# A change to a kernel

A Trainium2 kernel in raw Bass. Each change is traced through the code before it is run; then its result is given, and at the end why.

## The inputs

From the reference program:

~~~python
kernel_name = 'mk_seq_preln_d1_jaxref_r4_aff5db'
_drawn_inputs = setup_inputs
def setup_inputs(seed: int=0):
    np.random.seed(seed)
    _w = jnp.asarray
    def _L0_attn_setup():
        import jax, jax.numpy as jnp
        import numpy as np
        WINDOW = 16
        B, S, E, H = (2, 512, 256, 16)
        HD = E // H
        def _blocked_mask(seq_len: int) -> jnp.ndarray:
            i = jnp.arange(seq_len)[:, None]
            j = jnp.arange(seq_len)[None, :]
            return (j <= i) & (j >= i - WINDOW)
        key = jax.random.key(seed)
        k1, k2, k3, k4, k5, k6 = jax.random.split(key, 6)
        input_embeddings = jax.random.normal(k1, (B, S, E), dtype=jnp.float32)
        token_ids = jax.random.randint(k2, (B, S), 0, 8000, dtype=jnp.int64)
        in_proj_weight = jax.random.normal(k3, (3 * E, E), dtype=jnp.float32) * 0.02
        in_proj_bias = jax.random.normal(k4, (3 * E,), dtype=jnp.float32) * 0.02
        out_proj_weight = jax.random.normal(k5, (E, E), dtype=jnp.float32) * 0.02
        out_proj_bias = jax.random.normal(k6, (E,), dtype=jnp.float32) * 0.02
        return {'input_embeddings': input_embeddings, 'token_ids': token_ids, 'in_proj_weight': in_proj_weight, 'in_proj_bias': in_proj_bias, 'out_proj_weight': out_proj_weight, 'out_proj_bias': out_proj_bias}
    _L0_attn_in = _L0_attn_setup()
    def _L0_ffn_setup():
        import jax, jax.numpy as jnp
        import numpy as np
        D_MODEL = 256
        key = jax.random.key(seed)
        k_x, k_w, k_a1, k_a2 = jax.random.split(key, 4)
        x = jax.random.normal(k_x, (4, 512, D_MODEL), dtype=jnp.float32)
        weight = jax.random.normal(k_w, (D_MODEL, D_MODEL), dtype=jnp.float32) * 0.02
        aux_weight1 = jax.random.normal(k_a1, (D_MODEL, D_MODEL), dtype=jnp.float32) * 0.02
        aux_weight2 = jax.random.normal(k_a2, (D_MODEL, D_MODEL), dtype=jnp.float32) * 0.02
        bias = jnp.zeros((D_MODEL,), dtype=jnp.float32)
        return {'x': x, 'weight': weight, 'aux_weight1': aux_weight1, 'aux_weight2': aux_weight2, 'bias': bias}
    _L0_ffn_in = _L0_ffn_setup()
    _d = {'L0_attn_input_embeddings': _L0_attn_in['input_embeddings'], 'L0_attn_token_ids': _L0_attn_in['token_ids'], 'L0_attn_in_proj_weight': _L0_attn_in['in_proj_weight'], 'L0_attn_in_proj_bias': _L0_attn_in['in_proj_bias'], 'L0_attn_out_proj_weight': _L0_attn_in['out_proj_weight'], 'L0_attn_out_proj_bias': _L0_attn_in['out_proj_bias'], 'L0_ffn_weight': _L0_ffn_in['weight'], 'L0_ffn_aux_weight1': _L0_ffn_in['aux_weight1'], 'L0_ffn_aux_weight2': _L0_ffn_in['aux_weight2'], 'L0_ffn_bias': _L0_ffn_in['bias']}
    _x0 = _d['L0_attn_input_embeddings']
    _d['L0_attn_input_embeddings'] = jax.random.normal(jax.random.fold_in(jax.random.key(seed), 1), (4, 2048, 256), dtype=_x0.dtype)
    del _x0
    return _d
def setup_inputs(seed=0):
    import zlib
    import numpy as np
    out = dict(_drawn_inputs(seed))
    spreads = {'L0_ffn_bias': (0.0, 2.0)}
    factors = {'L0_attn_in_proj_weight': 8.0,
     'L0_attn_in_proj_bias': 8.0,
     'L0_attn_out_proj_weight': 8.0,
     'L0_attn_out_proj_bias': 12.593,
     'L0_ffn_weight': 8.0,
     'L0_ffn_aux_weight1': 8.0,
     'L0_ffn_aux_weight2': 8.0}
    for name, (base, spread) in spreads.items():
        noise = np.random.default_rng([zlib.crc32(name.encode()), seed]).standard_normal(out[name].shape)
        drawn = base * np.exp(spread * noise) if base else spread * noise
        out[name] = jnp.asarray(drawn.astype(out[name].dtype))
    for name, factor in factors.items():
        out[name] = (out[name] * factor).astype(out[name].dtype)
    return out
~~~

## The kernel

This version passes the check below. Parts that the changes do not touch are left out, as marked.

~~~python
from contextlib import ExitStack
import concourse.bass as bass
from concourse import mybir
F32 = mybir.dt.float32
BF16 = mybir.dt.bfloat16
F16 = mybir.dt.float16
I32 = mybir.dt.int32
ALU = mybir.AluOpType
ACT = mybir.ActivationFunctionType
AX = mybir.AxisListType
P = 128
BATCH, SEQ, EMB, HEADS = 4, 2048, 256, 16
HD = EMB // HEADS
WINDOW = 16
EPS = 1e-5
CHUNK = 512
CPB = SEQ // CHUNK
NCH = BATCH * CPB
TPC = CHUNK // P
HALVES = EMB // P
KBS = SEQ // P
HG = 4
PAIRS = BATCH * HALVES
PARTS = 3
Q_ROWS = (0, 0, 1, 0, 2, 1)
K_ROWS = (0, 1, 0, 2, 0, 1)
DOT = len(Q_ROWS) * HD
CONTRACT = DOT + PARTS
FAST_Q = (0, 0, 1)
FAST_K = (0, 1, 0)
FAST_DOT = len(FAST_Q) * HD
FAST_ROWS = FAST_DOT + 1
HALF_P = P // 2
GROUP_F = HG * HD
SCALE_UP = 1024.0
# ... lines 36 to 41 stand in the diff
MARGIN = 1.02
NEG = -3.0e38
def carry(eng, passed):
    eng.sem_inc(passed, 1)
def bass_preln_layer(nc, x, w_qkv_t, b_qk, b_v, w_o_t, b_o, w1_t, a1_t, a2, b_f, out):
    qk_full = nc.dram_tensor("qk_full", (PAIRS, 2, P, SEQ), F32, kind="Internal").ap()
    q_parts = nc.dram_tensor("q_parts", (PAIRS, 2, P, SEQ), F16, kind="Internal").ap()
    k_parts = nc.dram_tensor("k_parts", (PAIRS, 2, P, SEQ), F16, kind="Internal").ap()
    guards = nc.dram_tensor("guards", (PAIRS, HEADS // HALVES, SEQ), F16, kind="Internal").ap()
    q_exact = nc.dram_tensor("q_exact", (PAIRS, PARTS, P, SEQ), BF16, kind="Internal").ap()
    k_exact = nc.dram_tensor("k_exact", (PAIRS, PARTS, P, SEQ), BF16, kind="Internal").ap()
    row_guards = nc.dram_tensor("row_guards", (PAIRS, PARTS, HEADS // HALVES, SEQ), BF16, kind="Internal").ap()
    v_ones = nc.dram_tensor("v_ones", (PAIRS, 2, P, KBS, HG * 2 * HD), F32, kind="Internal").ap()
    context = nc.dram_tensor("context", (PAIRS, P, SEQ), F32, kind="Internal").ap()
    with ExitStack() as ctx:
        def sb(name, shape, dt=F32):
            return ctx.enter_context(nc.sbuf_tensor(name, shape, dt))
        keep = {
            "ident": sb("ident", [P, P]),
            "w_o": sb("w_o", [P, HALVES, EMB]),
            "w_ffn": sb("w_ffn", [P, HALVES, EMB]),
            "bias_o": sb("bias_o", [P, EMB]),
            "bias_f": sb("bias_f", [P, EMB]),
# ... lines 65 to 70 stand in the diff
            "guard_out": ctx.enter_context(nc.semaphore("guard_out")),
        }
        heads = {
            "qs": sb("qs", [P, 2, HG // 2, SEQ], F16),
            "ks": sb("ks", [P, 2, HG // 2, SEQ], F16),
            "vs": sb("vs", [P, 2, KBS, HG, 2 * HD]),
            "loaded": [ctx.enter_context(nc.semaphore(f"first_loaded{par}")) for par in range(2)],
        }
        project(nc, keep, heads, x, w_qkv_t, b_qk, b_v, w_o_t, b_o, w1_t, a1_t, a2, b_f,
                qk_full, q_parts, k_parts, guards, v_ones)
        attend(nc, keep, heads, q_parts, k_parts, guards, v_ones, context)
        general(nc, keep, keep["flag"], qk_full, q_exact, k_exact, row_guards, v_ones, context)
        finish(nc, keep, x, context, out)
def load_heads(sp, heads, n, par, loaded, q_parts, k_parts, guards, v_ones, stages=range(3)):
    def src(parts_dram, part, e):
        return parts_dram[bass.ds(n, 1), part, par * GROUP_F:(par + 1) * GROUP_F].rearrange(
            "o (u e d) t -> e d (o u) t", e=2, d=HD)[e]
    for e in range(2):
        for r in range(len(FAST_Q)):
            rows = slice(e * HALF_P + r * HD, e * HALF_P + (r + 1) * HD)
            if 0 in stages:
                sp.dma_start(heads["qs"][rows, par], src(q_parts, FAST_Q[r], e)).then_inc(loaded, 16)
            if 1 in stages:
                sp.dma_start(heads["ks"][rows, par], src(k_parts, FAST_K[r], e)).then_inc(loaded, 16)
        if 2 in stages:
            row = e * HALF_P + FAST_DOT
# ... lines 97 to 101 left out
def project(nc, keep, heads, x, w_qkv_t, b_qk, b_v, w_o_t, b_o, w1_t, a1_t, a2, b_f,
            qk_full, q_parts, k_parts, guards, v_ones):
    with ExitStack() as ctx:
        def sb(name, shape, dt=F32):
            return ctx.enter_context(nc.sbuf_tensor(name, shape, dt))
        def bank(name, shape):
            return ctx.enter_context(nc.psum_tensor(name, shape, F32))
        def sem(name):
            return ctx.enter_context(nc.semaphore(name))
        ident = keep["ident"]
# ... lines 112 to 118 left out
        head_of = sb("head_of", [P, HALVES, HEADS], BF16)
# ... lines 120 to 130 left out
        qk_sq = sb("qk_sq", [HEADS, 2, CPB])
        qk_max = sb("qk_max", [HEADS, 2])
        half_power = sb("half_power", [HEADS, 1])
        product = sb("product", [HEADS, 1])
        bound = sb("bound", [HEADS, 1])
        shift = sb("shift", [HEADS, 1])
        zeros = sb("zeros", [HEADS, SEQ], F16)
        guard = keep["guard"]
# ... lines 139 to 142 left out
        passed = sem("passed")
        ffn_in = sem("ffn_in")
        bias_qk_in = sem("bias_qk_in")
        w_qkv_in = sem("w_qkv_in")
        rest_in = sem("rest_in")
        consts = sem("consts")
        ones_set = sem("ones_set")
        cleared = sem("cleared")
        a12_ready = sem("a12_ready")
        a12_copied = sem("a12_copied")
        x_in = [sem("x_in0"), sem("x_in1")]
        stats_step = sem("stats_step")
        stats_done = sem("stats_done")
        eps_added = sem("eps_added")
        rstd_done = sem("rstd_done")
        xn_done = sem("xn_done")
        turned = sem("turned")
        turn_copied = sem("turn_copied")
        qk_ready = sem("qk_ready")
        qk_copied = sem("qk_copied")
        squared = sem("squared")
        q_bias_scaled = sem("q_bias_scaled")
        high_done = sem("high_done")
        low_done = sem("low_done")
        v_ready = sem("v_ready")
        v_copied = sem("v_copied")
        norms_ready = sem("norms_ready")
# ... lines 170 to 175 stand in the diff
        parts_out = [sem("parts_out0"), sem("parts_out1")]
        v_out = [sem("v_out0"), sem("v_out1")]
        guard_out = keep["guard_out"]
        x_tiles = x.rearrange("(c t p) e -> c p t e", t=TPC, p=P)
        block = ctx.enter_context(nc.Block())
        def over_chunks(eng, step):
            step(0, 0, 0, True)
            with eng.Fori(0, BATCH - 1) as b:
                for cc in range(1, CPB):
                    step(b * CPB + cc, b, cc, True)
                step((b + 1) * CPB, b + 1, 0, True)
            for cc in range(1, CPB):
                step((BATCH - 1) * CPB + cc, BATCH - 1, cc, cc < CPB - 1)
        def first_chunk(b, cc):
            return isinstance(b, int) and b == 0 and cc == 0
        def uses(b, cc):
            return b * (CPB // 2) + cc // 2
        @block.sync
        def _(sp):
            sp.dma_start(xin[:, 0], x_tiles[0]).then_inc(x_in[0], 16)
            for dst, src in ((a1t, a1_t), (a2s, a2), (w1t, w1_t)):
                sp.dma_start(dst[:], src.rearrange("(h p) n -> p h n", p=P)).then_inc(ffn_in, 16)
            sp.dma_start(bias_qk[:], b_qk).then_inc(bias_qk_in, 16)
            sp.dma_start(w_qkv[:], w_qkv_t.rearrange("(h p) n -> p h n", p=P)).then_inc(w_qkv_in, 16)
            sp.dma_start(xin[:, 1], x_tiles[1]).then_inc(x_in[1], 16)
            sp.dma_start(keep["w_o"][:], w_o_t.rearrange("(h p) n -> p h n", p=P)).then_inc(rest_in, 16)
            for dst, src in ((bias_v, b_v), (keep["bias_o"], b_o), (keep["bias_f"], b_f)):
                sp.dma_start(dst[:], src.partition_broadcast(P)).then_inc(rest_in, 16)
            def store_guard(b):
                sp.wait_ge(guard_done, b + 1)
                carry(sp, passed)
# ... lines 207 to 209 left out
            def store(c, b, cc, more):
                par = cc % 2
                last_two = isinstance(b, int) and cc >= CPB - 2
                if not last_two:
                    sp.wait_ge(xn_done, c + 1)
                    carry(sp, passed)
# ... lines 216 to 219 left out
                if isinstance(b, int) and b == BATCH - 1:
# ... lines 221 to 227 left out
                for j in range(4):
                    sp.wait_ge(low_done, c * 4 + j + 1 + 4)
                    carry(sp, passed)
# ... lines 231 to 237 left out
                carry(sp, passed)
# ... lines 239 to 242 left out
                    store_guard(b - 1)
            over_chunks(sp, store)
            store_guard(BATCH - 1)
            for par in range(2):
                sp.wait_ge(parts_out[par], NCH // 2 * 128)
                sp.wait_ge(v_out[par], NCH // 2 * 16)
        @block.gpsimd
        def _(pool):
            pool.memset(ident[:], 0.0).then_inc(consts, 1)
            pool.memset(head_of[:], 1.0).then_inc(consts, 1)
            pool.memset(keep["minus_half"][:], -0.5).then_inc(consts, 1)
            pool.memset(keep["eps"][:], EPS).then_inc(consts, 1)
            pool.wait_ge(consts, 4)
            pool.affine_select(out=ident[:], in_=ident[:], compare_op=ALU.not_equal, fill=1.0, base=0,
                               pattern=[[-1, P]], channel_multiplier=1).then_inc(consts, 1)
            pool.affine_select(out=head_of[:], in_=head_of[:], compare_op=ALU.is_ge, fill=0.0, base=0,
                               pattern=[[P, HALVES], [-HD, HEADS]], channel_multiplier=1).then_inc(consts, 1)
            pool.wait_ge(consts, 6)
            pool.affine_select(out=head_of[:], in_=head_of[:], compare_op=ALU.is_ge, fill=0.0, base=HD - 1,
                               pattern=[[-P, HALVES], [HD, HEADS]], channel_multiplier=-1).then_inc(consts, 1)
            pool.wait_ge(consts, 7)
            def rsqrt(c):
                pool.wait_ge(stats_done, c + 1)
                pool.tensor_tensor(var_eps[:], mean_var[:, :, 1], keep["eps"][:], ALU.add).then_inc(eps_added, 1)
                pool.wait_ge(eps_added, c + 1)
                pool.tensor_tensor(rstd[:], var_eps[:], keep["minus_half"][:], ALU.pow).then_inc(rstd_done, 1)
            def guard_of(b):
# ... lines 270 to 275 stand in the diff
                pool.tensor_scalar(shift[:], bound[:], -MARGIN * GUARD_Q, HEADROOM * GUARD_Q, ALU.mult,
                                   ALU.add).then_inc(shift_done, 1)
            def clear(piece):
                if piece == 0:
                    pool.memset(vaug[:], 1.0).then_inc(cleared, 1)
                    pool.wait_ge(cleared, 1)
                    pool.memset(zeros[:], 0.0).then_inc(cleared, 1)
                    pool.memset(half_power[:], 0.5).then_inc(cleared, 1)
                    pool.wait_ge(cleared, 3)
                par, unit, e = piece // 4, piece // 2 % 2, piece % 2
                pool.memset(heads["ks"][e * HALF_P + 32:(e + 1) * HALF_P, par, unit], GUARD_K).then_inc(ones_set, 1)
                pool.wait_ge(ones_set, piece + 1)
            for c in range(NCH):
                rsqrt(c)
                pool.wait_ge(rstd_done, c + 1)
                if c < 8:
                    clear(c)
                if c and c % CPB == 0:
                    guard_of(c // CPB - 1)
            guard_of(BATCH - 1)
        @block.vector
        def _(dve):
            dve.sem_inc(low_done, 4)
            dve.sem_inc(v_copied, TPC)
            def normalise_a(c, b, cc):
                par = cc % 2
                dve.wait_ge(x_in[par], uses(b, cc) * 16 + 16)
                for t in range(TPC):
                    dve.bn_stats(stats[:, t], xin[:, par, t]).then_inc(stats_step, 1)
                dve.wait_ge(stats_step, c * TPC + TPC)
                carry(dve, passed)
                for t in range(TPC):
                    last = dve.bn_aggr(mean_var[:, t], stats[:, t])
                last.then_inc(stats_done, 1)
            def normalise_b(c, b, cc):
                par = cc % 2
                dve.wait_ge(stats_done, c + 1)
                dve.wait_ge(rstd_done, c + 1)
# ... lines 314 to 329 left out
            def step(c, b, cc, more):
                par = cc % 2
                dve.wait_ge(parts_out[par], uses(b, cc) * 128)
                dve.wait_ge(v_out[par], uses(b, cc) * 16)
                nb, ncc = (b, cc + 1) if cc < CPB - 1 else (b + 1, 0)
                if more:
                    normalise_a(c + 1, nb, ncc)
                split(c, b, cc, 0)
                if more:
                    normalise_b(c + 1, nb, ncc)
                for j in range(1, 4):
                    split(c, b, cc, j)
                for t in range(TPC):
                    dve.wait_ge(v_ready, c * TPC + 2 * (t // 2) + 2)
                    dve.tensor_tensor(
                        vaug[:, par, :, t, :, 0:HD],
                        ps_v[:, t].rearrange("p (g h d) -> p g h d", g=HALVES * 2, h=HG),
                        bias_v[:].rearrange("p (g h d) -> p g h d", g=HALVES * 2, h=HG),
                        ALU.add).then_inc(v_copied, 1)
                if cc == 0 and not first_chunk(b, cc):
                    write_guard(b - 1)
                dve.wait_ge(norms_ready, c + 1)
                if cc == 0 and not first_chunk(b, cc):
                    dve.wait_ge(max_done, 2 * b)
                    carry(dve, passed)
                for w in range(2):
                    dve.tensor_reduce(qk_sq[:, w, cc:cc + 1], ps_norm[32 * w:32 * w + HEADS], AX.X,
# ... lines 357 to 363 stand in the diff
            dve.wait_ge(consts, 4)
            normalise_b(0, 0, 0)
            for half in range(HALVES):
                dve.wait_ge(a12_ready, HALVES)
                dve.tensor_copy(a12[:, half], ps_v[:, half]).then_inc(a12_copied, 1)
            for half in range(HALVES):
                dve.wait_ge(a12_ready, 2 * HALVES)
                dve.tensor_copy(keep["w_ffn"][:, half], ps_v[:, 2 + half]).then_inc(a12_copied, 1)
            dve.wait_ge(cleared, 3)
            dve.wait_ge(rest_in, 4 * 16)
            over_chunks(dve, step)
            write_guard(BATCH - 1)
        @block.scalar
        def _(act):
            act.sem_inc(squared, 4)
            act.wait_ge(bias_qk_in, 16)
            act.activation(bias_qk[:, 0:HALVES], bias_qk[:, 0:HALVES], ACT.Copy, scale=HD ** -0.5).then_inc(q_bias_scaled, 1)
            act.wait_ge(q_bias_scaled, 1)
            def copy_turned(c, cc):
                for half in range(HALVES):
                    act.wait_ge(turned, c * 2 + half + 1)
                    act.activation(xt[:, cc % 2, half], ps_turn[half][:], ACT.Identity).then_inc(turn_copied, 1)
            def step(c, b, cc, more):
                par = cc % 2
                act.wait_ge(parts_out[par], uses(b, cc) * 128)
                for j in range(4):
                    scale = HD ** -0.5 if j < HALVES else 1.0
                    act.wait_ge(qk_ready, c * 4 + j + 1)
                    act.wait_ge(low_done, c * 4 + j + 1)
                    act.activation(qk_f[:, par, j], ps_qk[:, j], ACT.Identity, bias=bias_qk[:, j:j + 1],
                                   scale=scale).then_inc(qk_copied, 1)
                    act.wait_ge(norms_ready, c)
                    act.activation(squares[:, j], ps_qk[:, j], ACT.Square, bias=bias_qk[:, j:j + 1],
                                   scale=scale).then_inc(squared, 1)
                if more:
                    copy_turned(c + 1, cc + 1)
            copy_turned(0, 0)
            over_chunks(act, step)
        @block.tensor
        def _(pe):
            def turn(c, half):
                carry(pe, passed)
# ... lines 406 to 424 left out
            def step(c, b, cc, more):
# ... lines 426 to 443 left out
                                         start=(k == 0), stop=(k == HALVES - 1))
                    last.then_inc(v_ready, 1)
                pe.wait_ge(squared, c * 4 + 4 + 4)
                if more:
                    pe.wait_ge(turn_copied, c * 2 + 4)
                for j in range(4):
                    at = 32 * (j // 2)
                    last = pe.matmul(ps_norm[at:at + HEADS], head_of[:, j % 2], squares[:, j],
                                     start=(j % 2 == 0), stop=(j % 2 == 1))
                last.then_inc(norms_ready, 1)
            over_chunks(pe, step)
def attend(nc, keep, heads, q_parts, k_parts, guards, v_ones, context):
    with ExitStack() as ctx:
        def sb(name, shape, dt=F32):
            return ctx.enter_context(nc.sbuf_tensor(name, shape, dt))
        def sem(name):
            return ctx.enter_context(nc.semaphore(name))
        RING = 32
        SBANKS = 6
        qs, ks, vs = heads["qs"], heads["ks"], heads["vs"]
        probs = sb("probs", [P, RING, CHUNK])
        allowed = sb("allowed", [P, BAND])
        sums = sb("sums", [P, CHUNK])
        inverse = sb("inverse", [P, CHUNK])
        ctx_t = sb("ctx_t", [P, 2, CHUNK])
        sums_fine = sb("sums_fine", [P, CHUNK])
# ... lines 470 to 480 stand in the diff
        TILES = 2 * CPB * KBS * HG
        EXPS = TILES // 2
        UNITS = TILES // HG
        STEPS = 2 * CPB
        SPARE = RING // HG
        def masked_units():
            found = {}
            for s in range(STEPS):
                qc = s % CPB
                for kb in range(KBS):
                    at = kb * P - qc * CHUNK
                    lo, hi = max(at, 0), min(at + BAND, CHUNK)
                    if lo < hi:
                        found[s * KBS + kb] = (lo, hi - lo, lo - at)
            return found
        MASKED = masked_units()
        MASKS = 2 * len(MASKED)
        class Run:
            def __init__(self, tag, loaded):
                self.loaded = loaded
                self.scored = sem(f"{tag}_scored")
                self.exped = sem(f"{tag}_exped")
                self.masked = sem(f"{tag}_masked")
                self.summed = sem(f"{tag}_summed")
                self.out_free = sem(f"{tag}_out_free")
                self.shuffled = sem(f"{tag}_shuffled")
# ... lines 507 to 523 left out
        def run_sync(sp, r):
            load(sp, 0, 1, r.loaded[1])
            sp.wait_ge(keep["guard_out"], BATCH * 32)
            def body(n, more):
                for par in range(2):
                    for qc in range(CPB):
                        s = par * CPB + qc
                        sp.wait_ge(r.checked, n * STEPS + s + 1)
                        carry(sp, passed)
# ... lines 533 to 538 left out
                    if more:
                        sp.wait_ge(r.summed, n * UNITS + (par + 1) * UNITS // 2 + SPARE)
                        carry(sp, passed)
# ... lines 542 to 545 left out
        def run_tensor(pe, r):
            def score(n, u):
# ... lines 548 to 551 left out
                for unit in range(HG // 2):
                    e = u * (HG // 2) + unit
                    done = bank_user(e)
                    if not (done <= 0 and isinstance(n, int) and n == 0):
                        pe.wait_ge(r.exped, n * EXPS + done)
# ... lines 557 to 561 left out
            def weigh(n, u):
# ... lines 563 to 566 left out
                pe.wait_ge(r.exped, n * EXPS + 2 * u + 2)
# ... lines 568 to 573 left out
            def body(n, more):
                for u in range(UNITS):
                    if u + 2 < UNITS:
                        score(n, u + 2)
                    elif more:
                        score(n + 1, u + 2 - UNITS)
# ... lines 580 to 583 left out
        def run_scalar(act, r):
            with act.Fori(0, PAIRS) as n:
                for e in range(EXPS):
                    act.wait_ge(r.scored, n * EXPS + e + 1)
                    act.wait_ge(r.summed, n * UNITS + (2 * e) // HG + 1)
                    a, b = 2 * bank_pair(e) * CHUNK, 2 * e % RING * CHUNK
                    act.activation(prob_ring[:, b:b + 2 * CHUNK], tile_ring[:, a:a + 2 * CHUNK],
                                   ACT.Exp, scale=1.0 / (SCALE_UP * SCALE_UP)).then_inc(r.exped, 1)
        def run_vector(dve, r):
            dve.sem_inc(r.summed, SPARE)
            dve.memset(sums_fine[:], 1.0).then_inc(r.out_free, 2)
            dve.wait_ge(r.out_free, 2)
            def evacuate(n, s):
                dve.wait_ge(r.summed, n * UNITS + (s + 1) * KBS + SPARE)
                dve.wait_ge(r.checked, n * STEPS + s)
                carry(dve, passed)
# ... lines 600 to 607 left out
                dve.scalar_tensor_tensor(out=sums_fine[:], in0=sums[:], scalar=LEAST_SUM, in1=sums_fine[:],
                                         op0=ALU.is_ge, op1=ALU.mult).then_inc(r.checked, 1)
            def mask(n, u):
                lo, cols, at = MASKED[u]
                for e in (2 * u, 2 * u + 1):
                    dve.wait_ge(r.exped, n * EXPS + e + 1)
# ... lines 614 to 617 left out
            def body(n, more):
                for u in range(EARLY, UNITS):
                    if u in MASKED:
                        mask(n, u)
                    s, kb = divmod(u, KBS)
                    if s and kb == EVACUATE_AT[s % CPB]:
                        evacuate(n, s - 1)
                for u in range(EARLY):
                    if more and u in MASKED:
                        mask(n + 1, u)
                evacuate(n, STEPS - 1)
            for u in range(EARLY):
                if u in MASKED:
                    mask(0, u)
            over_pairs(dve, body)
        block = ctx.enter_context(nc.Block())
        @block.sync
        def _(sp):
            run_sync(sp, first)
        @block.gpsimd
        def _(pool):
            pool.memset(allowed[:], 0.0).then_inc(consts, 1)
            pool.wait_ge(consts, 1)
            pool.affine_select(out=allowed[:], in_=allowed[:], compare_op=ALU.is_ge, fill=1.0, base=0,
                               pattern=[[1, BAND]], channel_multiplier=-1).then_inc(consts, 1)
            pool.wait_ge(consts, 2)
            pool.affine_select(out=allowed[:], in_=allowed[:], compare_op=ALU.is_ge, fill=1.0, base=WINDOW,
# ... lines 645 to 651 stand in the diff
            run_tensor(pe, first)
        @block.scalar
        def _(act):
            run_scalar(act, first)
        @block.vector
        def _(dve):
            dve.wait_ge(consts, 4)
            run_vector(dve, first)
            dve.wait_ge(first.checked, PAIRS * STEPS)
# ... lines 661 to 666 stand in the diff
    with ExitStack() as ctx:
        def sb(name, shape, dt=F32):
            return ctx.enter_context(nc.sbuf_tensor(name, shape, dt))
        def sem(name):
            return ctx.enter_context(nc.semaphore(name))
        whole = sb("g_whole", [P, SEQ])
        rest = sb("g_rest", [P, SEQ])
        pieces = sb("g_pieces", [P, PARTS, SEQ], BF16)
        qs = sb("g_qs", [CONTRACT, HG, SEQ], BF16)
        ks = sb("g_ks", [CONTRACT, HG, SEQ], BF16)
        vs = sb("g_vs", [P, KBS, HG, 2 * HD])
        probs = sb("g_probs", [P, HG, CHUNK])
        ident_bf = sb("g_ident", [P, P], BF16)
        blocked_bf = sb("g_blocked_bf", [P, BAND], BF16)
        row_max = sb("g_row_max", [P, HG * KBS])
        guard_f = sb("g_guard_f", [HG * KBS, P])
        guard_rest = sb("g_guard_rest", [HG * KBS, P])
        guard_parts = sb("g_guard_parts", [HG * KBS, PARTS, P], BF16)
        sums = sb("g_sums", [P, CHUNK])
        ctx_t = sb("g_ctx", [P, CHUNK])
        scores = ctx.enter_context(nc.psum_tensor("g_scores", [P, HG, CHUNK], F32))
        outs = ctx.enter_context(nc.psum_tensor("g_outs", [P, CHUNK], F32))
        line = scores[:].rearrange("p b q -> p (b q)")
        passed = sem("g_passed")
        whole_in = sem("g_whole_in")
        split_step = sem("g_split_step")
        split_done = sem("g_split_done")
        split_out = sem("g_split_out")
        consts = sem("g_consts")
        loaded = sem("g_loaded")
        row_scored = sem("g_row_scored")
        row_blocked = sem("g_row_blocked")
        row_maxed = sem("g_row_maxed")
        turned = sem("g_turned")
        guard_step = sem("g_guard_step")
        guard_ready = sem("g_guard_ready")
        guard_out = sem("g_guard_out")
        guard_in = sem("g_guard_in")
        scored = sem("g_scored")
        exped = sem("g_exped")
        summed = sem("g_summed")
        shuffled = sem("g_shuffled")
        inverted = sem("g_inverted")
        evacuated = sem("g_evacuated")
        ctx_out = sem("g_ctx_out")
# ... lines 712 to 717 stand in the diff
            return (lo, hi - lo, lo - at) if lo < hi else None
        def groups(eng, body):
            with eng.Fori(0, PAIRS) as n:
                for par in range(2):
                    body(n, par, n * 2 + par)
        def split_sync(sp):
            with sp.Fori(0, PAIRS) as n:
                for w in range(2):
                    it = n * 2 + w
                    sp.wait_ge(split_done, it)
                    carry(sp, passed)
                    sp.dma_start(whole[:], qk_full[bass.ds(n, 1), w].rearrange("o p t -> (o p) t")
                                 ).then_inc(whole_in, 16)
                    sp.wait_ge(split_done, it + 1)
                    carry(sp, passed)
                    dst = (q_exact, k_exact)[w]
                    sp.dma_start(dst[bass.ds(n, 1)].rearrange("o a p t -> p (o a) t"),
                                 pieces[:]).then_inc(split_out, 16)
            sp.wait_ge(split_out, 2 * PAIRS * 16)
        def split_vector(dve):
            with dve.Fori(0, PAIRS) as n:
                for w in range(2):
                    it = n * 2 + w
                    dve.wait_ge(whole_in, it * 16 + 16)
                    dve.wait_ge(split_out, it * 16)
                    dve.tensor_copy(pieces[:, 0], whole[:]).then_inc(split_step, 1)
# ... lines 744 to 749 left out
        def attend_sync(sp):
            def body(n, par, g):
# ... lines 752 to 755 left out
                carry(sp, passed)
# ... lines 757 to 760 left out
                sp.dma_start(vs[:].rearrange("p k h n -> p (k h n)"),
                             v_ones[bass.ds(n, 1), par].rearrange("o p k n -> (o p) (k n)")).then_inc(loaded, 16)
                sp.wait_ge(guard_ready, g + 1)
                carry(sp, passed)
                dst = row_guards[bass.ds(n, 1), :, par * HG:(par + 1) * HG].rearrange(
                    "o a h (k q) -> (o h k) a q", q=P)
                sp.dma_start(dst, guard_parts[:]).then_inc(guard_out, 16)
                sp.wait_ge(guard_out, g * 16 + 16)
                carry(sp, passed)
                sp.dma_start(qs[DOT:CONTRACT], row_guards[bass.ds(n, 1), :, par * HG:(par + 1) * HG].rearrange(
                    "o a h t -> (o a) h t")).then_inc(guard_in, 16)
                for qc in range(CPB):
                    sp.wait_ge(evacuated, g * CPB + qc + 1)
                    carry(sp, passed)
                    for h in range(HG):
                        at = par * 64 + h * HD
                        sp.dma_start(
                            context[bass.ds(n, 1), at:at + HD, qc * CHUNK:(qc + 1) * CHUNK].rearrange(
                                "o d t -> (o d) t"),
                            ctx_t[32 * h:32 * h + HD]).then_inc(ctx_out, 16)
            groups(sp, body)
            sp.wait_ge(ctx_out, 2 * PAIRS * CPB * HG * 16)
        def attend_tensor(pe):
            def body(n, par, g):
                pe.wait_ge(loaded, g * (LOADS * 16) + LOADS * 16)
                for row in range(ROWS):
# ... lines 787 to 793 stand in the diff
                    last.then_inc(row_scored, 1)
                pe.wait_ge(row_maxed, g * ROWS + ROWS)
                carry(pe, passed)
                pe.wait_ge(evacuated, g * CPB)
                carry(pe, passed)
                pe.transpose(outs[0:ROWS, 0:P], row_max[:], keep["ident"][:]).then_inc(turned, 1)
                pe.wait_ge(guard_in, g * 16 + 16)
# ... lines 801 to 807 stand in the diff
                        if band:
                            lo, cols, at = band
# ... lines 810 to 816 stand in the diff
                        last = pe.matmul(outs[32 * h:32 * h + 32], vs[:, kb, h], probs[:, h],
                                         start=(kb == 0), stop=(kb == KBS - 1))
                    last.then_inc(summed, 1)
# ... lines 820 to 825 stand in the diff
                act.activation(probs[:].rearrange("p h q -> p (h q)"), line, ACT.Exp).then_inc(exped, 1)
        def attend_vector(dve):
            dve.tensor_copy(ident_bf[:], keep["ident"][:]).then_inc(consts, 1)
            dve.tensor_copy(blocked_bf[:], keep["blocked"][:]).then_inc(consts, 1)
            dve.memset(ks[DOT:CONTRACT], 1.0).then_inc(consts, 1)
            def body(n, par, g):
                for row in range(ROWS):
                    qb = row % KBS
                    lo = max(qb * P - WINDOW, 0)
                    at = lo - (qb * P - WINDOW)
                    dve.wait_ge(row_scored, g * ROWS + row + 1)
                    band = line[:, lo:qb * P + P]
                    dve.tensor_tensor(band, band, keep["blocked"][:, at:BAND], ALU.add).then_inc(row_blocked, 1)
                    dve.wait_ge(row_blocked, g * ROWS + row + 1)
                    if row == 0:
                        dve.wait_ge(turned, g)
                    dve.tensor_reduce(row_max[:, row:row + 1], line, AX.X, ALU.max).then_inc(row_maxed, 1)
                dve.wait_ge(turned, g + 1)
                dve.wait_ge(guard_out, g * 16)
                dve.tensor_scalar(guard_f[:], outs[0:ROWS, 0:P], -1.0, None, ALU.mult).then_inc(guard_step, 1)
                dve.wait_ge(guard_step, g * 4 + 1)
                dve.tensor_copy(guard_parts[:, 0], guard_f[:]).then_inc(guard_step, 1)
                dve.wait_ge(guard_step, g * 4 + 2)
                dve.tensor_tensor(guard_rest[:], guard_f[:], guard_parts[:, 0], ALU.subtract).then_inc(guard_step, 1)
                dve.wait_ge(guard_step, g * 4 + 3)
                dve.tensor_copy(guard_parts[:, 1], guard_rest[:]).then_inc(guard_step, 1)
                dve.wait_ge(guard_step, g * 4 + 4)
                dve.tensor_tensor(guard_parts[:, 2], guard_rest[:], guard_parts[:, 1],
                                  ALU.subtract).then_inc(guard_ready, 1)
# ... lines 855 to 860 stand in the diff
                    dve.wait_ge(inverted, s + 1)
                    dve.wait_ge(ctx_out, s * (HG * 16))
                    dve.tensor_tensor(ctx_t[:], outs[:], sums[:], ALU.mult).then_inc(evacuated, 1)
            groups(dve, body)
        block = ctx.enter_context(nc.Block())
        def if_bad(eng, body):
            eng.wait_ge(keep["flag_ready"], 1)
            found = eng.value_load(flag[0:1, 0:1], min_val=0, max_val=1)
            with eng.If(found > 0):
                body()
        @block.sync
        def _(sp):
            def body():
                split_sync(sp)
                attend_sync(sp)
            if_bad(sp, body)
        @block.tensor
        def _(pe):
            if_bad(pe, lambda: attend_tensor(pe))
        @block.scalar
        def _(act):
            if_bad(act, lambda: attend_scalar(act))
        @block.vector
        def _(dve):
            def body():
                split_vector(dve)
                attend_vector(dve)
            if_bad(dve, body)
def finish(nc, keep, x, context, out):
    with ExitStack() as ctx:
        def sb(name, shape, dt=F32):
            return ctx.enter_context(nc.sbuf_tensor(name, shape, dt))
        def bank(name, shape):
            return ctx.enter_context(nc.psum_tensor(name, shape, F32))
        def sem(name):
            return ctx.enter_context(nc.semaphore(name))
        ident = keep["ident"]
# ... lines 898 to 912 left out
        passed = sem("f_passed")
# ... lines 914 to 933 left out
        def over_chunks(eng, step):
            with eng.Fori(0, BATCH - 1) as b:
                for cc in range(CPB):
                    step(b * CPB + cc, b, cc)
            for cc in range(CPB):
                step((BATCH - 1) * CPB + cc, BATCH - 1, cc)
        def ahead(b, cc, k):
            nb, ncc = b + (cc + k) // CPB, (cc + k) % CPB
            if isinstance(b, int) and nb >= BATCH:
# ... lines 943 to 945 left out
        def _(sp):
# ... lines 947 to 951 left out
            def step(c, b, cc):
                nxt = ahead(b, cc, CPB)
                if nxt:
                    sp.wait_ge(y_ready, c * TPC + TPC)
                    carry(sp, passed)
                    sp.wait_ge(biased, c + 1)
                    carry(sp, passed)
                    load(*nxt)
                sp.wait_ge(result_done, c + 1)
                carry(sp, passed)
# ... lines 962 to 969 left out
        def _(pool):
            bias = keep["bias_o"][:].unsqueeze(1).to_broadcast([P, TPC, EMB])
# ... lines 972 to 974 left out
            def rsqrt(c, b, cc):
                pool.wait_ge(stats_done, c + 1)
                pool.tensor_tensor(var_eps[:], mean_var[:, :, 1], keep["eps"][:], ALU.add).then_inc(eps_added, 1)
                pool.wait_ge(eps_added, c + 1)
                pool.tensor_tensor(rstd[:], var_eps[:], keep["minus_half"][:], ALU.pow).then_inc(rstd_done, 1)
# ... lines 980 to 992 left out
        def _(dve):
            def add_attention(c, b, cc):
# ... lines 995 to 1002 left out
                carry(dve, passed)
# ... lines 1004 to 1014 left out
            def step(c, b, cc):
# ... lines 1016 to 1020 left out
                for t in range(TPC):
                    dve.wait_ge(f_ready, c * TPC + 2 * (t // 2) + 2)
                    dve.tensor_tensor(pre[:, t], ps_f[:, t], keep["bias_f"][:], ALU.add).then_inc(pre_done, 1)
# ... lines 1024 to 1042 left out
        def _(pe):
            def project_out(c, b, cc):
                pe.wait_ge(data_in[cc], b * 32 + 32)
                for t in range(TPC):
                    if not (isinstance(b, int) and b == 0 and cc < 2):
                        pe.wait_ge(x2_done, (c - 2) * TPC + 2 * (t // 2) + 2)
                    for k in range(HALVES):
                        last = pe.matmul(ps_y[:, cc % 2, t], ctx_in[:, cc, k, t * P:(t + 1) * P], keep["w_o"][:, k],
                                         start=(k == 0), stop=(k == HALVES - 1))
                    last.then_inc(y_ready, 1)
            def step(c, b, cc):
                pe.wait_ge(xn_done, c + 1)
                pe.wait_ge(turn_copied, c * 2)
                carry(pe, passed)
# ... lines 1057 to 1065 left out
                for t in range(TPC):
                    for k in range(HALVES):
                        last = pe.matmul(ps_f[:, t], xt[:, k, t * P:(t + 1) * P], keep["w_ffn"][:, k],
# ... lines 1069 to 1073 left out
def kernel(**inputs):
# ... lines 1075 to 1080 left out
    arrays = {
        "x": get("attn_input_embeddings").reshape(BATCH * SEQ, EMB),
# ... lines 1083 to 1098 left out
    args.append(nc.dram_tensor("out_0", (BATCH * SEQ, EMB), F32, kind="ExternalOutput").ap())
    bass_preln_layer(nc, *args)
    r = _run(nc, [feed], core_ids=[0])
    return r.results[0]["out_0"].reshape(BATCH, SEQ, EMB)
~~~

## The check

Each version is built for the chip and then run in the instruction-level simulator with its race detector on. The run must end, and the outputs must be finite and agree with the reference within bounds. A version can fail by a data race, a semaphore race, a deadlock, NaN or inf, wrong values, a read of memory that it has not written, or a refusal by the build. The simulator fills memory that was never written with NaN and refuses most reads of bytes that still belong to an earlier tile. The race detector takes semaphore waits and drains, with what follows from them, as order. Queue order serves between TensorE's matmuls and transposes, except in the row-tile case below; on another engine it does not order a compute instruction's write after an earlier compute instruction's read, whatever the distance. It also counts as data races, when nothing orders them, two engines on one PSUM bank and 32-partition quadrant, reads included; two matmuls from different row tiles of one tiling mode into one bank and quadrant; and two Pool instructions in which different Q7 cores both read or both write the same 16 partitions, the cores being counted from each operand's start partition. A wait on an engine's compute instruction covers its earlier compute instructions. Most reads of SBUF or PSUM bytes last written under another tensor's name are refused, padding included.

## Change 1, to the kernel above

~~~diff
--- before.py
+++ after.py
@@ -36,6 +36,8 @@
 GUARD_K = 4096.0
 GUARD_Q = SCALE_UP * SCALE_UP / GUARD_K
 HEADROOM = 32.0
+NORM2_LIMIT = 3600.0
+BOUND2_LIMIT = 57600.0
 BAND = P + WINDOW
 LEAST_SUM = 1e-26
 SUM_FLOOR = 1e-30
@@ -65,6 +67,7 @@
             "minus_half": sb("minus_half", [P, TPC]),
             "eps": sb("eps", [P, TPC]),
             "guard": sb("guard", [HEADS, SEQ], F16),
+            "worst": sb("worst", [HEADS, 3, BATCH]),
             "blocked": sb("blocked", [P, BAND]),
             "flag": sb("flag", [1, 1], I32),
             "flag_ready": ctx.enter_context(nc.semaphore("flag_ready")),
@@ -170,6 +173,7 @@
         norms_copied = sem("norms_copied")
         max_done = sem("max_done")
         product_done = sem("product_done")
+        worst_done = sem("worst_done")
         bound_done = sem("bound_done")
         shift_done = sem("shift_done")
         guard_done = sem("guard_done")
@@ -270,6 +274,8 @@
                 pool.wait_ge(max_done, 2 * b + 2)
                 pool.tensor_tensor(product[:], qk_max[:, 0:1], qk_max[:, 1:2], ALU.mult).then_inc(product_done, 1)
                 pool.wait_ge(product_done, b + 1)
+                pool.tensor_copy(keep["worst"][:, 0:2, b], qk_max[:]).then_inc(worst_done, 1)
+                pool.tensor_copy(keep["worst"][:, 2:3, b], product[:]).then_inc(worst_done, 1)
                 pool.tensor_tensor(bound[:], product[:], half_power[:], ALU.pow).then_inc(bound_done, 1)
                 pool.wait_ge(bound_done, b + 1)
                 pool.wait_ge(guard_done, b)
@@ -357,7 +363,7 @@
                                       ALU.max).then_inc(norms_copied, 1)
                 if cc == CPB - 1:
                     dve.wait_ge(norms_copied, c * 2 + 2)
-                    dve.wait_ge(product_done, b)
+                    dve.wait_ge(worst_done, 2 * b)
                     for w in range(2):
                         dve.tensor_reduce(qk_max[:, w:w + 1], qk_sq[:, w], AX.X, ALU.max).then_inc(max_done, 1)
             normalise_a(0, 0, 0)
@@ -470,11 +476,14 @@
         fine = sb("fine", [P, 1])
         bad = sb("bad", [P, 1])
         any_bad = sb("any_bad", [P, 1])
+        over = sb("over", [HEADS, 3, BATCH])
+        over_any = sb("over_any", [HEADS, 1])
         scores = ctx.enter_context(nc.psum_tensor("scores", [P, SBANKS, CHUNK], F32))
         outs = ctx.enter_context(nc.psum_tensor("outs", [P, 2, CHUNK], F32))
         passed = sem("a_passed")
         consts = sem("a_consts")
         fine_ready = sem("fine_ready")
+        over_step = sem("over_step")
         all_bad = sem("all_bad")
         tile_ring = scores[:].rearrange("p b q -> p (b q)")
         prob_ring = probs[:].rearrange("p b q -> p (b q)")
@@ -645,7 +654,7 @@
                                pattern=[[-1, BAND]], channel_multiplier=1).then_inc(consts, 1)
             pool.wait_ge(consts, 3)
             pool.tensor_scalar(keep["blocked"][:], allowed[:], 1.0, -NEG, ALU.subtract, ALU.mult).then_inc(consts, 1)
-            pool.wait_ge(fine_ready, 2)
+            pool.wait_ge(fine_ready, 3)
             pool.partition_all_reduce(any_bad[:], bad[:], P, bass.bass_isa.ReduceOp.max).then_inc(all_bad, 1)
         @block.tensor
         def _(pe):
@@ -661,6 +670,13 @@
             dve.tensor_reduce(fine[:], sums_fine[:], AX.X, ALU.min).then_inc(fine_ready, 1)
             dve.wait_ge(fine_ready, 1)
             dve.tensor_scalar(bad[:], fine[:], -1.0, 1.0, ALU.mult, ALU.add).then_inc(fine_ready, 1)
+            dve.tensor_scalar(over[:, 0:2], keep["worst"][:, 0:2], NORM2_LIMIT, None, ALU.is_ge).then_inc(over_step, 1)
+            dve.tensor_scalar(over[:, 2:3], keep["worst"][:, 2:3], BOUND2_LIMIT, None, ALU.is_ge).then_inc(over_step, 1)
+            dve.wait_ge(over_step, 2)
+            dve.tensor_reduce(over_any[:], over[:], AX.XY, ALU.max).then_inc(over_step, 1)
+            dve.wait_ge(fine_ready, 2)
+            dve.wait_ge(over_step, 3)
+            dve.tensor_tensor(bad[0:HEADS], bad[0:HEADS], over_any[:], ALU.max).then_inc(fine_ready, 1)
             dve.wait_ge(all_bad, 1)
             dve.tensor_copy(keep["flag"][:], any_bad[0:1]).then_inc(keep["flag_ready"], 1)
 def general(nc, keep, flag, qk_full, q_exact, k_exact, row_guards, v_ones, context):
@@ -712,6 +728,7 @@
         ROWS = HG * KBS
         UNITS = CPB * KBS
         LOADS = 2 * len(Q_ROWS) + 1
+        BEGUN = 1000
         def masked(kb, qc):
             at = kb * P - qc * CHUNK
             lo, hi = max(at, 0), min(at + BAND, CHUNK)
@@ -787,7 +804,7 @@
                     h, qb = divmod(row, KBS)
                     pe.wait_ge(row_maxed, g * ROWS + row)
                     if row == 0:
-                        pe.wait_ge(exped, g * UNITS)
+                        pe.wait_ge(exped, g * UNITS + BEGUN)
                     for c in range(CPB):
                         last = pe.matmul(scores[:, c], qs[0:DOT, h, qb * P:(qb + 1) * P],
                                          ks[0:DOT, h, c * CHUNK:(c + 1) * CHUNK], start=True, stop=True)
@@ -801,7 +818,7 @@
                 for u in range(UNITS):
                     qc, kb = divmod(u, KBS)
                     band = masked(kb, qc)
-                    pe.wait_ge(exped, g * UNITS + u)
+                    pe.wait_ge(exped, g * UNITS + u + BEGUN)
                     for h in range(HG):
                         last = pe.matmul(scores[:, h], ks[:, h, kb * P:(kb + 1) * P],
                                          qs[:, h, qc * CHUNK:(qc + 1) * CHUNK], start=True, stop=not band)
@@ -810,7 +827,7 @@
                             last = pe.matmul(scores[:, h, lo:lo + cols], ident_bf[:],
                                              blocked_bf[:, at:at + cols], start=False, stop=True)
                     last.then_inc(scored, 1)
-                    pe.wait_ge(exped, g * UNITS + u + 1)
+                    pe.wait_ge(exped, g * UNITS + u + 1 + BEGUN)
                     if kb == 0:
                         pe.wait_ge(evacuated, g * CPB + qc)
                     for h in range(HG):
@@ -820,6 +837,7 @@
             pe.wait_ge(consts, 3)
             groups(pe, body)
         def attend_scalar(act):
+            act.sem_inc(exped, BEGUN)
             with act.Fori(0, 2 * PAIRS * UNITS) as u:
                 act.wait_ge(scored, u + 1)
                 act.wait_ge(summed, u)
@@ -855,6 +873,7 @@
                 for qc in range(CPB):
                     s = g * CPB + qc
                     dve.wait_ge(summed, g * UNITS + (qc + 1) * KBS)
+                    carry(dve, passed)
                     dve.stream_shuffle(sums[:], outs[:], mask=[HD] * 32).then_inc(shuffled, 1)
                     dve.wait_ge(shuffled, s + 1)
                     dve.reciprocal(sums[:], sums[:]).then_inc(inverted, 1)
~~~

### Trace

1. Hunks in order.
 - Constants `NORM2_LIMIT`, `BOUND2_LIMIT`.
 - `keep["worst"]`, [16, 3, 4] F32, 48 bytes per partition.
 - Semaphore `worst_done`.
 - `guard_of(b)`: two Pool copies into `worst`, reading `qk_max` and `product`.
 - DVE step at `cc == CPB - 1`: wait on `product_done, b` becomes `worst_done, 2 * b`.
 - attend: `over` (48 bytes), `over_any` (4 bytes), semaphore `over_step`.
 - Pool: `fine_ready` wait goes from 2 to 3.
 - DVE: two compares, a reduce, a max into `bad[0:HEADS]`.
 - general: `BEGUN = 1000`; three PE waits on `exped` are offset; ACT starts with `sem_inc(exped, BEGUN)`.
 - general DVE: one `carry` before `stream_shuffle`.

2. Shapes and legality in `guard_of`. `keep["worst"][:, 0:2, b]` has a Python integer b (0..3, from `c // CPB - 1` in a Python loop, then `BATCH - 1`). It is [16, 2] with step 4 elements, against `qk_max` [16, 2]. `worst[:, 2:3, b]` is [16, 1] against `product` [16, 1]. Both operands are SBUF, F32, start partition 0. `tensor_copy` on GpSimd is legal, and only Q7 core 0 takes part, so no core-against-core partition overlap arises.

3. Are the copies' inputs complete? `qk_max` comes from DVE, and `pool.wait_ge(max_done, 2 * b + 2)` stands above. `product` is waited for by `product_done, b + 1`. At b = 0 these are 2 and 1; at b = 3, 8 and 4. Both reads have their producer's completion before them.

4. Could DVE overwrite `qk_max` while the new copy reads it? The old wait `product_done, b` covered only the multiply. The new wait needs 2b increments, two per batch: b = 0 waits 0, b = 1 waits 2, b = 3 waits 6. Guard b itself cannot begin before DVE's `max_done` for batch b, so the count at that wait can be at most 2b. Reaching it means every copy of batches 0..b-1 finished. The multiply precedes the copies and had been waited for. Ordered.

5. Is `product` rewritten while a copy from the batch before still reads it? Pool queue order alone would not serve for a write after a read. The chain is: copy b-1 increments `worst_done`; DVE waits for 2b; DVE increments `max_done` to 2b + 2; Pool waits for that and multiplies. The `pow` read is covered by Pool's own `bound_done, b + 1` wait. The chain closes the hazard.

6. Can the changed wait form a cycle? DVE at chunk 7 (b = 1, cc = 3) waits for `worst_done` 2, from `guard_of(0)`, which Pool calls at c = 4 after `rsqrt(4)`. That needs `stats_done` 5, given by DVE in step 3, and `max_done` 2, also step 3. The copies stand before `pool.wait_ge(guard_done, b)`. For b = 3, `guard_of(2)` runs at c = 12, needing stats from step 11 and `max_done` 6 from step 11. No cycle.

7. The read of `worst` in attend is by DVE, from Pool's writes in the earlier block. All twelve columns are written: 0:2 and 2:3 for b = 0..3. Is there an order? The last Pool `shift` comes after the copies and increments `shift_done`; the body of `write_guard(BATCH - 1)`, where that would be consumed, is left out. A printed chain exists for it: `run_sync` begins after `guard_out` at `BATCH * 32`, whose DMAs follow `sp.wait_ge(guard_done, b + 1)`, and attend's results depend on it. The block boundary also lies between; the existing `keep["ident"]` is made and used across blocks in the same manner. For batches 0..2 the `worst_done` wait itself gives the order. The name stays `worst`, allocated in the outer scope, so no bytes are recycled.

8. New DVE instructions in attend. `over[:, 0:2]` is [16, 2, 4] and `over[:, 2:3]` is [16, 1, 4], disjoint, one `over_step` each. `wait_ge(over_step, 2)` precedes the reduce, which reads all of `over`. The scalar form `LIMIT, None, ALU.is_ge` has the shape of `tensor_scalar(guard_f[:], ..., -1.0, None, ALU.mult)`. The reduce is along two free axes, [16, 3, 4] to [16, 1]; reducing along the free dimension is what VectorE does, and the result count is one per partition.

9. `bad` is written in full, `fine_ready` becomes 2, and DVE waits for 2 and for `over_step` 3 before the in-place max. All inputs start at partition 0, so no quadrant mismatch. The output covers 16 of 128 partitions; the remaining 112 keep the first write. Pool waits for 3, hence for both writes. The increments are all DVE's, in sequence, and the waits of 1 and 2 between them leave no alternative increment to satisfy 3.

10. Does the flag change for these inputs? Weight spread is 0.16 over 256 normalised inputs, so a k element has standard deviation near 2.56, squared norm near 16 × 6.55 = 105; q is scaled by 0.25, near 6.6. Maxima over 2048 positions are perhaps three times that: about 320 and 20, both below 3600, product about 6400, below 57600. The flag stays 0 if `sums_fine` was fine before, and the general branch is skipped. Had it tripped, it would go to the slower exact path, which is meant to give the same values.

11. general's counters, were it entered. ACT adds 1000 then one per unit. PE for g = 0, row 0 waits 1000; u = 0 waits 1000 then 1001; the last, g = 15, u = 63, waits 15·64 + 64 + 1000 = 2024 of 2024. All three printed PE waits carry the offset. ACT waits on `scored` and `summed` only, after its own increment, so no cycle. Values up to 2024 are below the 4096 that `ctx_out` already reaches. Is 1000 too big for one `sem_inc`? The Trainium skill does not say; printed explicit `sem_inc` amounts are small (8 at most). This is a residual build risk. Lines 752-755 of `attend_sync` are left out; a wait on `exped` there could be weakened, but only inside the skipped branch.

12. The added `carry(dve, passed)` increments `g_passed`, a name in scope; no printed wait reads it. It takes no order away.

13. Space: the new tensors hold 100 bytes per partition in attend; growth is small. Two semaphores are added in separate scopes.

14. Weighing. No fault certain or possible was found on the printed lines. The riskiest new access is Pool's copy out of `qk_max` beside DVE's next reduce into it, closed by `dve.wait_ge(worst_done, 2 * b)`. What remains is the build's view of `sem_inc(exped, 1000)` and of the `AX.XY` reduce. The forecast is a pass.

Verdict before the run: it passes the check (chance of passing: 84 in 100).

### Result

The version passed the check. It also gave the right result on a Trainium2 chip.

## Why change 1 passed

A near version was refused by the build:

~~~text
AssertionError: tensor_tensor on nc.gpsimd: max with in0 dt.float32, in1 dt.float32 and out dt.float32 has no Pool-engine datapath: with a floating-point out the Pool engine runs only pow, or add, subtract and mult on floating-point inputs (neuron-cc: NCC_IBIR766 "the Pool engine only supports pow/add/subtract/mult for float TensorTensor", or NCC_IXCG966 / NCC_IXCG083 when in0 is a 32- or 64-bit integer); use nc.vector.tensor_tensor
  line 82, in bass_preln_layer: project(nc, keep, heads, x, w_qkv_t, b_qk, b_v, w_o_t, b_o, w1_t, a1_t, a2, b_f,
  line 253, in project: @block.gpsimd
  line 304, in _: guard_of(c // CPB - 1)
[cut]
~~~

From that version to this one (the hunks that bear on the fault; one other is left out):

~~~diff
--- before.py
+++ after.py
@@ -68,5 +68,5 @@
             "eps": sb("eps", [P, TPC]),
             "guard": sb("guard", [HEADS, SEQ], F16),
-            "worst": sb("worst", [HEADS, 3]),
+            "worst": sb("worst", [HEADS, 3, BATCH]),
             "blocked": sb("blocked", [P, BAND]),
             "flag": sb("flag", [1, 1], I32),
@@ -275,9 +275,6 @@
                 pool.tensor_tensor(product[:], qk_max[:, 0:1], qk_max[:, 1:2], ALU.mult).then_inc(product_done, 1)
                 pool.wait_ge(product_done, b + 1)
-                if b:
-                    pool.wait_ge(worst_done, 2 * b)
-                worst = keep["worst"]
-                pool.tensor_tensor(worst[:, 0:2], worst[:, 0:2], qk_max[:], ALU.max).then_inc(worst_done, 1)
-                pool.tensor_tensor(worst[:, 2:3], worst[:, 2:3], product[:], ALU.max).then_inc(worst_done, 1)
+                pool.tensor_copy(keep["worst"][:, 0:2, b], qk_max[:]).then_inc(worst_done, 1)
+                pool.tensor_copy(keep["worst"][:, 2:3, b], product[:]).then_inc(worst_done, 1)
                 pool.tensor_tensor(bound[:], product[:], half_power[:], ALU.pow).then_inc(bound_done, 1)
                 pool.wait_ge(bound_done, b + 1)
@@ -291,6 +288,5 @@
                     pool.memset(zeros[:], 0.0).then_inc(cleared, 1)
                     pool.memset(half_power[:], 0.5).then_inc(cleared, 1)
-                    pool.memset(keep["worst"][:], 0.0).then_inc(cleared, 1)
-                    pool.wait_ge(cleared, 4)
+                    pool.wait_ge(cleared, 3)
                 par, unit, e = piece // 4, piece // 2 % 2, piece % 2
                 pool.memset(heads["ks"][e * HALF_P + 32:(e + 1) * HALF_P, par, unit], GUARD_K).then_inc(ones_set, 1)
@@ -481,5 +477,5 @@
         bad = sb("bad", [P, 1])
         any_bad = sb("any_bad", [P, 1])
-        over = sb("over", [HEADS, 3])
+        over = sb("over", [HEADS, 3, BATCH])
         over_any = sb("over_any", [HEADS, 1])
         scores = ctx.enter_context(nc.psum_tensor("scores", [P, SBANKS, CHUNK], F32))
@@ -678,5 +674,5 @@
             dve.tensor_scalar(over[:, 2:3], keep["worst"][:, 2:3], BOUND2_LIMIT, None, ALU.is_ge).then_inc(over_step, 1)
             dve.wait_ge(over_step, 2)
-            dve.tensor_reduce(over_any[:], over[:], AX.X, ALU.max).then_inc(over_step, 1)
+            dve.tensor_reduce(over_any[:], over[:], AX.XY, ALU.max).then_inc(over_step, 1)
             dve.wait_ge(fine_ready, 2)
             dve.wait_ge(over_step, 3)
~~~

The easiest place to break was the running record of worst norms in `guard_of`, on Pool. It needs a maximum over four batches, and the build refuses that as a float `tensor_tensor` on this engine. The rule comes from the message: with a floating-point output, a Pool `tensor_tensor` runs only `pow`, or add, subtract and mult on floating-point inputs.

The near version wrote `pool.tensor_tensor(worst[:, 0:2], worst[:, 0:2], qk_max[:], ALU.max)`, and a second max for `product`. The message names max with dt.float32 operands on nc.gpsimd, called through `guard_of`. It does not say which of the two; the first is likely.

This version writes `pool.tensor_copy(keep["worst"][:, 0:2, b], qk_max[:])` and a second copy for `product`, three columns per batch, so `worst` and `over` gain a BATCH axis. The Trainium skill's GPSIMD reference lists `tensor_copy` among that engine's operations. The maximum moves to DVE: `dve.tensor_reduce(over_any[:], over[:], AX.XY, ALU.max)`. All twelve columns are written, so the zero memset of `worst` is no longer needed.

Timing holds by `dve.wait_ge(worst_done, 2 * b)`, which keeps DVE from rewriting `qk_max` before the earlier copies finish. No run shows the version without that wait (not run).

The trace in hindsight. The forecast was right. Step 2 settled the engine question that the near version failed (`tensor_copy` on GpSimd), and steps 4 and 5 the reuse of `qk_max` and `product`.

Step 7 is false in "`run_sync` begins after `guard_out`": `load(sp, 0, 1, r.loaded[1])` is issued before `sp.wait_ge(keep["guard_out"], BATCH * 32)`. Its `guard_out` chain for batch 3 also rested on the left-out body of `write_guard`; the block boundary that it names does not.

Step 10's norms are estimates. Step 11 left the unseen lines of `attend_sync` open.

The build accepted `sem_inc(exped, BEGUN)` and the `AX.XY` reduce, which settles step 14's two doubts about building. The result does not show whether the general branch ran.

To carry over. When a change adds arithmetic on Pool, check the operation and dtypes against what that engine accepts: a float maximum by `tensor_tensor` is refused there, while copying per-batch values and reducing them later on VectorE builds. Then check that the wait before the source is rewritten counts the new copies.
